# A change to a kernel

A Trainium2 kernel in raw Bass. Each change is traced through the code before it is run; then its result is given, and at the end why.

## The inputs

From the reference program:

~~~python
kernel_name = 'mk_seq_preln_d1_jaxref_r8_0c5eb3'
~~~

The reference program's inputs, by name, type and shape:

~~~text
L0_attn_x: float32 [32, 256, 128]
L0_attn_Wq: float32 [128, 128]
L0_attn_Wk: float32 [128, 128]
L0_attn_Wv: float32 [128, 128]
L0_attn_Wo: float32 [128, 128]
L0_ffn_gate_kernel: float32 [128, 16]
L0_ffn_gate_bias: float32 [16]
L0_ffn_w_gate: float32 [16, 128, 64]
L0_ffn_w_up: float32 [16, 128, 64]
L0_ffn_w_down: float32 [16, 64, 128]
L0_ffn_sw_gate: float32 [128, 128]
L0_ffn_sw_up: float32 [128, 128]
L0_ffn_sw_down: float32 [128, 128]
~~~

## The kernel

This version passes the check below. Parts that the changes do not touch are left out, as marked.

~~~python
from collections import namedtuple
from contextlib import ExitStack
import concourse.bass as bass
from concourse import mybir
F32 = mybir.dt.float32
F32R = mybir.dt.float32r
BF16 = mybir.dt.bfloat16
ALU = mybir.AluOpType
ACT = mybir.ActivationFunctionType
AX_X = mybir.AxisListType.X
P = 128
B, T, C = 32, 256, 128
H, D, W = 16, 8, 64
E, M = 16, 64
TOP_K, N_GROUP, TOPK_GROUP, ROUTE_SCALE = 4, 4, 2, 2.5
EPS = 1e-5
Q_SCALE = float(D) ** -0.5
GB = 2
NG = B // GB
TOK = GB * T
NT = TOK // P
Q = 32
NQ = T // Q
NSB = GB * NQ
HG = H // 4
KW = W + Q
NU = NSB // 2
NP = E // 2
NF = NP + 1
assert NU == NP == 8
STEPS = 8
LN1 = 0
XT = 1
QP, VP, RP = 2, 3, 4
QC = (4, 8)
QC_LOW = (4, 9)
KP = (6, 8)
KC = (7, 10)
SC = 8
TR = 9
PV = 11
OE = 14
OT, ON, OW = 14, 15, 16
LN2 = 17
XT2 = 19
LG = 24
RT = 24
CT = 27
SH = 27
FF = 28
SP_BUFS = 4
DN = 29
YE = 36
YT = 39
RING = (3, 6)
EARLY, POST, WEIGHTS, LATE = range(4)
KEY_PLACE = (EARLY, LATE)
USES = sorted([(stage % STEPS, place, stage) for place, stages in (
    (EARLY, (VP, RP, RP + 1, KP[0], YT, LG)), (LATE, (XT, QP, RP, RP + 1, KP[1], XT2, XT2 + 4)),
    (POST, (OT, OT + 4, ON, ON + 4, OW, OW + 4)), (WEIGHTS, (CT,)))
    for stage in stages])
assert len({use[:2] for use in USES}) == len(USES)
SPLIT = (VP, *KP, XT, QP, XT2, XT2 + 4, ON, ON + 4)
LOOP_FIRST, LOOP_END = 6, NG
LAST_SLOT = NG - 1 + YT // STEPS
Slot = namedtuple("Slot", "n par fixed pair")
Use = namedtuple("Use", "bank before high")
Group = namedtuple("Group", "n par fixed")
def at(slot, s, stage, stride=1, count=1):
    for k in range(count):
        d = stage + k * stride
        if d % STEPS == s:
            off = d // STEPS
            if slot.fixed and not 0 <= slot.n - off < NG:
                return None, 0
            return Group(slot.n - off, (slot.par + off) % 2, slot.fixed), k
    return None, 0
def shared_use(slot, s, place):
    def before(n, s, place):
        return [stage for m in range(n + 1) for a, b, stage in USES
                if 0 <= m - stage // STEPS < NG and (m < n or (a, b) < (s, place))]
    def counts(stages, bank):
        mine = stages[bank::2]
        return len(mine), sum(stage in SPLIT for stage in mine)
    stages = before(slot.n if slot.fixed else LOOP_FIRST + slot.par, s, place)
    bank = len(stages) % 2
    count, high = counts(stages, bank)
    if not slot.fixed:
        first, after = (counts(before(n, 0, 0), bank) for n in (LOOP_FIRST, LOOP_FIRST + 2))
        turns = slot.pair - LOOP_FIRST // 2
        count, high = turns * (after[0] - first[0]) + count, turns * (after[1] - first[1]) + high
    return Use(bank, count, high)
def slot_before(slot):
    if slot.fixed:
        return Slot(slot.n - 1, 1 - slot.par, True, None)
    return Slot(slot.n - 1, 1 - slot.par, False, slot.pair - (slot.par == 0))
def turn(g):
    return (g.n - g.par) * 8 + 16
def spread_turn(g, k):
    return 32 * (g.n * (NP // SP_BUFS) + k // SP_BUFS + 1)
CONSTS = {"ident": P, "headrow": 4, "grouprow": HG, "headcol": 32, "lower": N_GROUP * N_GROUP,
          "band": 2 * KW, "ident4": P, "spreadq": 4 * P}
CONST_AT, CONST_COLS = {}, 0
for _name, _cols in CONSTS.items():
    CONST_AT[_name] = CONST_COLS
    CONST_COLS += _cols
KEPT = CONST_AT["band"]
WQ, WK, WV, WO, GK = 0, C, 2 * C, 3 * C, 4 * C
WG = GK + E
WU = WG + NF * P
W_COLS = WU + NF * P
LOADS, FFN_LOADS = 4, 3
PREPARE = 4
ORDER_PER_SLOT = 5
ROUTING_PARTS = 18
ROUTING_PLACES = 7
def preln_block_kernel(nc, x, w_att, gate_b, w_gu, w_down, sw_down, consts, out):
    with ExitStack() as ctx:
        def sb(name, shape, dt=F32):
            return ctx.enter_context(nc.sbuf_tensor(name, shape, dt))
        def sem(name):
            return ctx.enter_context(nc.semaphore(name))
# ... lines 123 to 125 left out
        wd = sb("wd", [P, NF, C])
        band = sb("band", [P, 2, KW], BF16)
        ident4 = sb("ident4", [P, P], BF16)
# ... lines 129 to 132 left out
        X = sb("X", [P, 2, NT, C])
# ... lines 134 to 154 left out
        v_hi = sb("v_hi", [P, NT, C], F32R)
        v_lo = sb("v_lo", [P, NT, C], F32R)
        v_bd = sb("v_bd", [P, 2, NSB, HG, 2, 32])
        neg_max = sb("neg_max", [P, 2, HG])
        probs = sb("probs", [P, 2, 2, HG, KW])
        probsT = sb("probsT", [P, 2, HG, NQ, 3, Q])
        o_f = sb("o_f", [P, 2, T])
        o_rs = sb("o_rs", [P, 8, 4])
        o_n = sb("o_n", [P, 2, P])
        oT_hi = sb("oT_hi", [P, T], F32R)
        oT_lo = sb("oT_lo", [P, T], F32R)
        H2 = sb("H2", [P, 2, NT, C])
        OUT = sb("OUT", [P, 2, NT, C])
        xn2 = sb("xn2", [P, 2, C])
        x2_hi = sb("x2_hi", [P, 2, TOK], F32R)
        x2_lo = sb("x2_lo", [P, 2, TOK], F32R)
        th_r = sb("th_r", [P, NT * E])
        sc = sb("sc", [P, NT * E])
        pair = sb("pair", [P, NT * N_GROUP, 6])
        gs = sb("gs", [P, NT * N_GROUP])
# ... lines 175 to 187 left out
        cT = sb("cT", [E, TOK])
        th = sb("th", [P, TOK])
        fa = sb("fa", [P, TOK])
        gate = sb("gate", [P, 2, TOK])
        tu = sb("tu", [P, 2, TOK])
        spread = sb("spread", [P, SP_BUFS, TOK])
        hh = sb("hh", [P, 2, TOK])
        hs = sb("hs", [P, TOK])
        gate2 = sb("gate2", [P, TOK])
        y_f = sb("y_f", [P, TOK])
        spare = probsT[:, :, :, :, :, :].rearrange("p b g t c q -> p (b g t c q)")
        stage = spare[:, 0:W_COLS]
        cst_stage = spare[:, W_COLS:W_COLS + CONST_COLS - KEPT]
        weights_t = nc.dram_tensor("weights_by_expert", (2, E, TOK), F32, kind="Internal").ap()
        PS = ctx.enter_context(nc.psum_tensor("PS", [P, 8, 512], F32))
        def const(name, rows=P):
            at_ = CONST_AT[name]
            if at_ >= KEPT:
                return cst_stage[0:rows, at_ - KEPT:at_ - KEPT + CONSTS[name]]
            return cst[0:rows, at_:at_ + CONSTS[name]]
        ident = const("ident")
        headrow = const("headrow")
        grouprow = const("grouprow")
        headcol = const("headcol")
        lower = const("lower").rearrange("p (i j) -> p i j", i=N_GROUP)
        def tiles(ap):
            return ap.rearrange("p (n c) -> p n c", c=C)
        def blocks(ap):
            return ap.rearrange("p (a q) -> p a q", q=Q)
        s_w = sem("first_weights_loaded")
        s_wf = sem("ffn_weights_loaded")
        s_cst = sem("constants_ready")
        s_ones = sem("ones_beside_values")
        s_x = [sem("x_even_loaded"), sem("x_odd_loaded")]
        s_x2 = [sem("x_again_even_loaded"), sem("x_again_odd_loaded")]
        s_cp = [sem("h2_even_copied"), sem("h2_odd_copied")]
        s_st = [sem("even_stored"), sem("odd_stored")]
        s_mv1 = sem("mean_var1_ready")
        s_mv2 = sem("mean_var2_ready")
# ... lines 227 to 232 left out
        s_filled = [sem("shared0_filled"), sem("shared1_filled")]
        s_high = [sem("shared0_high_out"), sem("shared1_high_out")]
        s_taken = [sem("shared0_taken"), sem("shared1_taken")]
# ... lines 236 to 259 left out
        s_dn = sem("ffn_in_psum")
        s_y = sem("ffn_ready")
        def taken(eng, slot, s, place):
            use = shared_use(slot, s, place)
            eng.wait_ge(s_taken[use.bank], use.before + 1)
        def filled(eng, slot, s, place):
            use = shared_use(slot, s, place)
            eng.wait_ge(s_filled[use.bank], use.before + 1)
            return use.bank, PS[:, RING[use.bank], :]
        x_t = x.rearrange("(g n p) c -> g p n c", n=NT, p=P)
        out_t = out.rearrange("(g n p) c -> g p n c", n=NT, p=P)
        def run_slots(eng, body):
            for n in range(LOOP_FIRST):
                body(Slot(n, n % 2, True, None))
            with eng.Fori(LOOP_FIRST // 2, LOOP_END // 2) as pair_of_slots:
                body(Slot(pair_of_slots * 2, 0, False, pair_of_slots))
                body(Slot(pair_of_slots * 2 + 1, 1, False, pair_of_slots))
            for n in range(LOOP_END, LAST_SLOT + 1):
                body(Slot(n, n % 2, True, None))
        block = ctx.enter_context(nc.Block())
        @block.sync
        def _(sp):
            sp.dma_start(X[:, 0, :, :], x_t[0]).then_inc(s_x[0], 16)
            sp.dma_start(cst[:, :], consts[:, 0:KEPT]).then_inc(s_w, 16)
            sp.dma_start(stage[:, 0:WG], w_att).then_inc(s_w, 16)
            sp.dma_start(cst_stage, consts[:, KEPT:CONST_COLS]).then_inc(s_w, 16)
            sp.dma_start(bias_b[:, :], gate_b.partition_broadcast(P)).then_inc(s_w, 16)
            sp.dma_start(stage[:, WG:W_COLS], w_gu).then_inc(s_wf, 16)
            sp.dma_start(wd[:, 0:NP, :], w_down.rearrange("(j p) c -> p j c", p=P)).then_inc(s_wf, 16)
            sp.dma_start(wd[:, NP, :], sw_down).then_inc(s_wf, 16)
            def load_x(sl, g):
                if not (g.fixed and g.n < 2):
                    taken(sp, slot_before(sl), XT % STEPS, LATE)
                sp.dma_start(X[:, g.par, :, :], x_t[g.n]).then_inc(s_x[g.par], 16)
            def spread_out(g, k):
                for e in range(2):
                    sp.dma_start(spread[M * e:M * e + M, k % SP_BUFS, :],
                                 weights_t[g.par, 2 * k + e].partition_broadcast(M)
                                 ).then_inc(s_spread[k % SP_BUFS], 16)
            def slot(sl):
                if not (sl.fixed and not 0 < sl.n < NG):
                    load_x(sl, Group(sl.n, sl.par, sl.fixed))
                for s in range(STEPS):
                    g, _ = at(sl, s, 25)
                    if g:
                        taken(sp, slot_before(sl), (OW + 4) % STEPS, POST)
                        if not (g.fixed and g.n < 2):
                            sp.wait_ge(s_st[g.par], turn(g) - 16)
                        sp.dma_start(OUT[:, g.par, :, :], H2[:, g.par, :, :]).then_inc(s_cp[g.par], 16)
                    g, _ = at(sl, s, 12)
                    if g:
                        if not (g.fixed and g.n < 2):
                            taken(sp, slot_before(sl), (OW + 4) % STEPS, POST)
                        sp.dma_start(X2[:, g.par, :, :], x_t[g.n]).then_inc(s_x2[g.par], 16)
                    g, _ = at(sl, s, CT)
                    if g:
                        taken(sp, sl, CT % STEPS, WEIGHTS)
                        sp.dma_start(weights_t[g.par], cT[:, :]).then_inc(s_wt, 16)
                        if not (g.fixed and g.n == 0):
                            sp.wait_ge(s_h, g.n * NP)
                        sp.wait_ge(s_wt, 16 * g.n + 16)
                        for k in range(SP_BUFS):
                            spread_out(g, k)
                    g, n = at(sl, s, FF + 1, 1, NP - SP_BUFS)
                    if g:
                        sp.wait_ge(s_h, g.n * NP + n + 1)
                        spread_out(g, n + SP_BUFS)
                    g, _ = at(sl, s, YT)
                    if g:
                        taken(sp, sl, YT % STEPS, EARLY)
                        sp.dma_start(out_t[g.n], OUT[:, g.par, :, :]).then_inc(s_st[g.par], 16)
            run_slots(sp, slot)
            for par in range(2):
                sp.wait_ge(s_st[par], 16 * NG // 2)
        @block.gpsimd
        def _(pool):
            tt = nc.gpsimd.tensor_tensor
            nc.gpsimd.memset(half_neg[:, :], -0.5).then_inc(s_pool, 1)
            nc.gpsimd.memset(eps[:, :], EPS).then_inc(s_pool, 1)
            pool.wait_ge(s_pool, 2)
            def slot(sl):
                for s in range(STEPS):
                    if sl.fixed and sl.n == 0 and s == 1:
                        pool.wait_ge(s_w, 16 * LOADS)
                    g, _ = at(sl, s, LN1)
                    if g:
                        pool.wait_ge(s_mv1, g.n + 1)
                        wide = [P, NT, C]
                        tt(ve1[:, :], mv1[:, :, 1], eps[:, :], ALU.add).then_inc(s_rs1, 1)
                        tt(X[:, g.par, :, :], X[:, g.par, :, :], mv1[:, :, 0:1].broadcast_to(wide),
                           ALU.subtract).then_inc(s_xc, 1)
# ... lines 351 to 407 left out
        def _(act):
            def copy(dst, src, **kw):
                return nc.scalar.activation(dst, src, ACT.Copy, **kw)
            act.wait_ge(s_w, 16 * LOADS)
            copy(w_hi[:, 0:WG], stage[:, 0:WG]).then_inc(s_cst, 1)
            def slot(sl):
                for s in range(STEPS):
# ... lines 415 to 418 left out
                    if sl.fixed and sl.n == 0 and s == PREPARE:
                        act.wait_ge(s_wf, 16 * FFN_LOADS)
                        act.wait_ge(s_cst, 2)
                        copy(w_hi[:, WG:W_COLS], stage[:, WG:W_COLS]).then_inc(s_cst, 1)
                    g, b = at(sl, s, OE, 4, GB)
                    if g:
                        act.wait_ge(s_o_ps, g.n * GB + b + 1)
                        copy(o_f[:, :, :], PS[:, 2, :].rearrange("p (j q) -> p j q", j=2)).then_inc(s_o, 1)
                    g, _ = at(sl, s, VP)
                    if g:
                        side, bank = filled(act, sl, s, EARLY)
                        copy(v_hi[:, :, :], tiles(bank)).then_inc(s_high[side], 1)
                    def keys(b):
                        g, _ = at(sl, s, KP[b])
                        if g:
                            side, bank = filled(act, sl, s, KEY_PLACE[b])
                            if not (g.fixed and g.n == 0 and b == 0):
                                act.wait_ge(s_k_hi, g.n * GB + b)
                            copy(kr_hi[:, :], bank[:, 0:T]).then_inc(s_high[side], 1)
                    keys(0)
                    g, _ = at(sl, s, LG)
                    if g:
                        side, bank = filled(act, sl, s, EARLY)
                        nc.scalar.activation(th_r[:, :], bank[:, 0:NT * E], ACT.Tanh,
                                             scale=0.5).then_inc(s_taken[side], 1)
                    g, k = at(sl, s, FF, 1, NP)
                    if g:
                        act.wait_ge(s_g, g.n * NF + k + 2)
                        nc.scalar.activation(th[:, :], PS[:, 4, :], ACT.Tanh, scale=0.5).then_inc(s_th, 1)
                        copy(gate[:, k % 2, :], PS[:, 4, :]).then_inc(s_gate, 1)
                    g, b = at(sl, s, ON, 4, GB)
                    if g:
                        side, bank = filled(act, sl, s, POST)
                        copy(oT_hi[:, :], bank[:, 0:T]).then_inc(s_high[side], 1)
                    g, _ = at(sl, s, CT)
                    if g:
                        side, bank = filled(act, sl, s, WEIGHTS)
                        if not (g.fixed and g.n == 0):
                            act.wait_ge(s_wt, 16 * g.n)
                        copy(cT[:, :], bank[0:E, :], scale=0.5).then_inc(s_taken[side], 1)
                    g, _ = at(sl, s, SH)
                    if g:
                        act.wait_ge(s_g, g.n * NF + 1)
                        if not (g.fixed and g.n == 0):
                            act.wait_ge(s_fa, g.n)
                        nc.scalar.activation(th[:, :], PS[:, 4, :], ACT.Tanh, scale=0.5).then_inc(s_th, 1)
                    keys(1)
                    g, _ = at(sl, s, QP)
                    if g:
                        if not (g.fixed and g.n == 0):
                            act.wait_ge(s_q_hi, g.n * GB)
                        side, bank = filled(act, sl, s, LATE)
                        copy(qr_hi[:, :], bank, scale=Q_SCALE).then_inc(s_high[side], 1)
                    g, _ = at(sl, s, XT)
                    if g:
                        side, bank = filled(act, sl, s, LATE)
                        copy(xT_hi[:, :], bank).then_inc(s_high[side], 1)
                    g, b = at(sl, s, XT2, 4, GB)
                    if g:
                        side, bank = filled(act, sl, s, LATE)
                        copy(x2_hi[:, g.par, T * b:T * b + T], bank[:, 0:T]).then_inc(s_high[side], 1)
                    g, u = at(sl, s, SC, 1, NU)
                    if g:
                        j0 = Q if u % 4 == 0 else 0
                        if u >= 2 or not (g.fixed and g.n == 0):
                            act.wait_ge(s_pt, g.n * NU + u - 1)
                        for tt in range(2):
                            act.wait_ge(s_m, 2 * (g.n * NU + u) + tt + 1)
                            for a in range(HG):
                                ins = nc.scalar.activation(
# ... lines 489 to 491 left out
                    for b in range(GB):
# ... lines 493 to 495 left out
                        if pair_ == 0:
                            if b == 0:
                                taken(act, sl, QP % STEPS, LATE)
                            if not (g.fixed and g.n == 0):
                                act.wait_ge(s_s, 2 * ((g.n - 1) * NU + 4 * b + 4))
                        for a in (2 * pair_, 2 * pair_ + 1):
                            ins = copy(q_hi[:, NQ * b:NQ * b + NQ, a, :],
# ... lines 503 to 505 left out
                    for b in range(GB):
                        g, _ = at(sl, s, KC[b])
                        if g:
                            taken(act, sl, KP[b] % STEPS, KEY_PLACE[b])
                            if not (g.fixed and g.n == 0):
                                act.wait_ge(s_s, 2 * ((g.n - 1) * NU + 4 * b + 4))
                            for a in range(HG):
                                ins = copy(k_hi[:, a, T * b:T * b + T], kr_hi[:, :].bitcast(F32),
                                           scale=grouprow[:, a:a + 1])
                            ins.then_inc(s_k_hi, 1)
                    g, _ = at(sl, s, YE)
                    if g:
                        act.wait_ge(s_dn, g.n + 1)
                        copy(y_f[:, :], PS[:, 7, :]).then_inc(s_y, 1)
            run_slots(act, slot)
        @block.vector
        def _(dve):
            v_ = nc.vector
            v_.memset(zero_bf[:, :], 0.0)
            v_.memset(cum[:, :, :, :], 0.0)
            order = {"before": 0, "done": 0}
            def link(sl, ins):
                order["done"] += 1
                ins.then_inc(s_dve, 1)
                loop = 0 if sl.fixed else (sl.n - LOOP_FIRST) * ORDER_PER_SLOT
                dve.wait_ge(s_dve, order["before"] + loop + order["done"])
            def split_low(dst, src, high):
                return v_.tensor_tensor(dst, src, high.bitcast(F32), ALU.subtract)
            def high_out(sl, s, place):
                use = shared_use(sl, s, place)
                dve.wait_ge(s_high[use.bank], use.high + 1)
                return use.bank, PS[:, RING[use.bank], :]
            def stats(sl, src, n, st, mv):
                for a in range(n):
                    ins = v_.bn_stats(st[:, a, :], src[:, a, :])
                link(sl, ins)
                v_.memset(holder[:, :], 0.0)
                for a in range(n):
                    ins = v_.bn_aggr(mv[:, a, :], st[:, a, :])
                return ins
# ... lines 546 to 624 left out
            def slot(sl):
# ... lines 626 to 628 left out
                for s in range(STEPS):
                    if sl.fixed and sl.n == 0 and s == 1:
                        dve.wait_ge(s_w, 16 * LOADS)
                        v_.tensor_copy(spreadq[:, :, :], const("spreadq").rearrange("p (a k) -> p a k", a=4))
                        v_.tensor_copy(band[:, :, :], const("band").rearrange("p (a k) -> p a k", a=2))
                        v_.tensor_copy(ident4[:, :], const("ident4"))
                        dve.wait_ge(s_cst, 1)
                        v_.tensor_tensor(w_lo[:, 0:WG], stage[:, 0:WG], w_hi[:, 0:WG].bitcast(F32),
                                         ALU.subtract).then_inc(s_cst, 1)
                    if sl.fixed and sl.n == 0 and s == PREPARE:
                        dve.wait_ge(s_cst, 3)
                        v_.tensor_tensor(w_lo[:, WG:W_COLS], stage[:, WG:W_COLS], w_hi[:, WG:W_COLS].bitcast(F32),
                                         ALU.subtract).then_inc(s_cst, 1)
                        dve.wait_ge(s_cst, 4)
                    g, u = at(sl, s, TR, 1, NU)
                    if g:
                        b, t0 = u // 4, 2 * (u % 4)
                        dve.wait_ge(s_p, 2 * (g.n * NU + u + 1))
                        c0 = 1 if u % 4 == 0 else 0
                        for tt in range(2):
# ... lines 649 to 654 left out
                    if g:
                        side, bank = high_out(sl, s, EARLY)
                        split_low(v_lo[:, :, :], tiles(bank), v_hi[:, :, :]).then_inc(s_taken[side], 1)
                    def keys(b):
                        g, _ = at(sl, s, KP[b])
                        if g:
                            side, bank = high_out(sl, s, KEY_PLACE[b])
                            if not (g.fixed and g.n == 0 and b == 0):
                                dve.wait_ge(s_k_lo, HG * (g.n * GB + b))
                            split_low(kr_lo[:, :], bank[:, 0:T], kr_hi[:, :]).then_inc(s_taken[side], 1)
                    g, _ = at(sl, s, YT)
                    if g:
                        side, bank = filled(dve, sl, s, EARLY)
                        dve.wait_ge(s_cp[g.par], turn(g))
                        v_.tensor_tensor(OUT[:, g.par, :, :], tiles(bank), OUT[:, g.par, :, :],
                                         ALU.add).then_inc(s_taken[side], 1)
                    keys(0)
                    def values(place, a):
                        side, bank = filled(dve, sl, s, place)
                        v_.tensor_tensor(v_bd[:, g.par, a:a + 13:4, :, 0, :],
                                         bank.rearrange("p (n g f) -> p n g f", g=HG, f=32),
                                         headcol.unsqueeze(1).unsqueeze(1).broadcast_to([P, NT, HG, 32]),
                                         ALU.mult).then_inc(s_taken[side], 1)
                    g, half = at(sl, s, RP, 1, 2)
                    if g:
                        values(EARLY, 2 * half)
                    g, _ = at(sl, s, LN1)
                    if g:
                        dve.wait_ge(s_x[g.par], turn(g))
                        stats(sl, X[:, g.par, :, :], NT, st1, mv1).then_inc(s_mv1, 1)
                    routing(sl, s, 1)
                    g, k = at(sl, s, FF, 1, NP)
                    if g:
                        dve.wait_ge(s_th, g.n * NF + k + 2)
                        dve.wait_ge(s_u, g.n * NF + k + 2)
                        v_.scalar_tensor_tensor(tu[:, k % 2, :], th[:, :], 1.0, PS[:, 5, :], ALU.add,
                                                ALU.mult).then_inc(s_tu, 1)
# ... lines 692 to 694 left out
                    for tt in range(2):
                        if g:
                            j0 = Q if u % 4 == 0 else 0
                            if not (g.fixed and g.n == 0 and u == 0):
                                dve.wait_ge(s_p, 2 * (g.n * NU + u) + tt - 1)
                            dve.wait_ge(s_s, 2 * (g.n * NU + u) + tt + 1)
                            src = PS[:, tt, 0:HG * KW].rearrange("p (g k) -> p g k", g=HG)
                            v_.tensor_reduce(neg_max[:, tt, :], src[:, :, j0:KW],
                                             AX_X, ALU.max, negate=True).then_inc(s_m, 1)
                        routing(sl, s, 4 + tt)
                    g, b = at(sl, s, LN2, 4, GB)
# ... lines 706 to 708 left out
                    g, b = at(sl, s, OT, 4, GB)
                    if g:
                        side, bank = filled(dve, sl, s, POST)
                        o_t = bank.rearrange("p (a k v d) -> p a k v d", k=2, v=4, d=D)
                        link(sl, v_.reciprocal(o_rs[:, :, :], o_t[:, :, 1, :, 0]))
                        v_.tensor_tensor(o_n[:, :, :].rearrange("p n (a v d) -> p (n a) v d", v=4, d=D),
                                         o_t[:, :, 0, :, :],
                                         o_rs[:, :, :].unsqueeze(3).broadcast_to([P, 8, 4, D]),
                                         ALU.mult).then_inc(s_taken[side], 1)
                    g, b = at(sl, s, ON, 4, GB)
                    if g:
                        side, bank = high_out(sl, s, POST)
                        split_low(oT_lo[:, :], bank[:, 0:T], oT_hi[:, :]).then_inc(s_taken[side], 1)
                    g, b = at(sl, s, OW, 4, GB)
                    if g:
                        side, bank = filled(dve, sl, s, POST)
                        dve.wait_ge(s_x2[g.par], turn(g))
                        if b == 0 and not (g.fixed and g.n < 2):
                            dve.wait_ge(s_cp[g.par], turn(g) - 16)
                        v_.tensor_tensor(H2[:, g.par, 2 * b:2 * b + 2, :], tiles(bank[:, 0:T]),
                                         X2[:, g.par, 2 * b:2 * b + 2, :], ALU.add).then_inc(s_taken[side], 1)
                    g, _ = at(sl, s, SH)
                    if g:
                        f = g.n * NF + 1
                        dve.wait_ge(s_th, f)
                        v_.scalar_tensor_tensor(fa[:, :], th[:, :], 1.0, PS[:, 4, :], ALU.add,
                                                ALU.mult).then_inc(s_fa, 1)
                        dve.wait_ge(s_fa, g.n + 1)
                        dve.wait_ge(s_u, f)
                        v_.scalar_tensor_tensor(hs[:, :], fa[:, :], 0.5, PS[:, 5, :], ALU.mult,
                                                ALU.mult).then_inc(s_tu, 1)
# ... lines 740 to 745 left out
                    if g:
                        if not (g.fixed and g.n == 0):
                            dve.wait_ge(s_q_lo, g.n * 8)
                        side, bank = high_out(sl, s, LATE)
                        v_.scalar_tensor_tensor(qr_lo[:, :], bank, Q_SCALE, qr_hi[:, :].bitcast(F32),
                                                ALU.mult, ALU.subtract).then_inc(s_taken[side], 1)
                    g, _ = at(sl, s, XT)
                    if g:
                        side, bank = high_out(sl, s, LATE)
                        split_low(xT_lo[:, :], bank, xT_hi[:, :]).then_inc(s_taken[side], 1)
                    g, b = at(sl, s, XT2, 4, GB)
                    if g:
# ... lines 758 to 768 left out
        def _(pe):
            mm = nc.tensor.matmul
            def exact3(dst, l_hi, l_lo, r_hi, r_lo):
                mm(dst, l_hi, r_hi, start=True, stop=False)
                mm(dst, l_lo, r_hi, start=False, stop=False)
                return mm(dst, l_hi, r_lo, start=False, stop=True)
            def w2(n, cols=C):
                return w_hi[:, n:n + cols], w_lo[:, n:n + cols]
            pe.wait_ge(s_w, 16 * LOADS)
            def gate_up(g, j, f):
                if not (g.fixed and g.n == 0 and f == 0):
                    pe.wait_ge(s_tu, g.n * NF + f)
                x2 = x2_hi[:, g.par, :], x2_lo[:, g.par, :]
                if g.fixed and g.n == 0 and f == 0:
                    pe.wait_ge(s_cst, 4)
                    pe.wait_ge(s_wf, 16 * FFN_LOADS)
                if not (g.fixed and g.n * NP + f <= 1):
                    pe.wait_ge(s_gate, g.n * NP + max(f - 1, 0))
                exact3(PS[:, 4, :], *w2(WG + P * j), *x2).then_inc(s_g, 1)
                exact3(PS[:, 5, :], *w2(WU + P * j), *x2).then_inc(s_u, 1)
            def slot(sl):
                for s in range(STEPS):
# ... lines 791 to 816 left out
                    def free(place):
                        use = shared_use(sl, s, place)
                        if not (sl.fixed and use.before == 0):
                            pe.wait_ge(s_taken[use.bank], use.before)
                        return use.bank, PS[:, RING[use.bank], :]
                    def keys(b):
                        g, _ = at(sl, s, KP[b])
                        if g:
                            side, bank = free(KEY_PLACE[b])
                            r = slice(T * b, T * b + T)
                            exact3(bank[:, 0:T], *w2(WK), xT_hi[:, r], xT_lo[:, r]).then_inc(s_filled[side], 1)
                    keys(0)
                    g, _ = at(sl, s, VP)
                    if g:
                        side, bank = free(EARLY)
                        for n in range(NT):
                            r = slice(P * n, P * n + P)
                            ins = exact3(bank[:, r], xT_hi[:, r], xT_lo[:, r], *w2(WV))
                        ins.then_inc(s_filled[side], 1)
                    def values(place, a):
                        side, bank = free(place)
                        if a == 0:
                            taken(pe, sl, VP % STEPS, EARLY)
                        mm(bank, spreadq[:, a, :], v_hi[:, :, :], start=True, stop=False)
                        mm(bank, spreadq[:, a, :], v_lo[:, :, :], start=False, stop=True).then_inc(s_filled[side], 1)
                    g, half = at(sl, s, RP, 1, 2)
                    if g:
                        values(EARLY, 2 * half)
                    g, _ = at(sl, s, LG)
                    if g:
                        side, bank = free(EARLY)
                        taken(pe, slot_before(sl), (XT2 + 4) % STEPS, LATE)
                        for n in range(NT):
                            r = slice(P * n, P * n + P)
                            ins = exact3(bank[:, E * n:E * n + E], x2_hi[:, g.par, r], x2_lo[:, g.par, r],
                                         *w2(GK, E))
                        ins.then_inc(s_filled[side], 1)
                    g, _ = at(sl, s, YT)
                    if g:
                        side, bank = free(EARLY)
                        pe.wait_ge(s_y, g.n + 1)
                        for n in range(NT):
                            ins = nc.tensor.transpose(bank[:, P * n:P * n + P], y_f[:, P * n:P * n + P], ident)
                        ins.then_inc(s_filled[side], 1)
                    g, k = at(sl, s, FF, 1, NP)
                    if g:
                        gate_up(g, k, k + 1)
                    g, u = at(sl, s, SC, 1, NU)
                    if g:
                        if u == 0:
                            pe.wait_ge(s_q_hi, g.n * GB + 1)
                            pe.wait_ge(s_q_lo, g.n * 8 + 4)
                            pe.wait_ge(s_k_hi, g.n * GB + 1)
                            pe.wait_ge(s_k_lo, HG * (g.n * GB + 1))
                        if u == NU // 2:
                            pe.wait_ge(s_q_hi, g.n * GB + 2)
                            pe.wait_ge(s_q_lo, g.n * 8 + 8)
                            pe.wait_ge(s_k_hi, g.n * GB + 2)
                            pe.wait_ge(s_k_lo, HG * (g.n * GB + 2))
                        j0 = Q if u % 4 == 0 else 0
                        for tt in range(2):
                            if not (g.fixed and g.n == 0 and u == 0):
                                pe.wait_ge(s_p, 2 * (g.n * NU + u) + tt - 1)
                            t = 2 * (u % 4) + tt
                            dst = PS[:, tt, 0:HG * KW].rearrange("p (g k) -> p g k", g=HG)
                            mm(dst[:, :, j0:KW], ident4[:, :],
                               band[:, int(t == 0), j0:KW].unsqueeze(1).broadcast_to([P, HG, KW - j0]),
                               start=True, stop=False, skip_group_check=True)
                            nk = min(KW, (t + 1) * Q)
                            q1 = (u // 4) * T + (t + 1) * Q
                            for ql, kl in ((q_hi, k_hi), (q_lo, k_hi), (q_hi, k_lo)):
                                ins = mm(dst[:, :, KW - nk:KW],
                                         ql[:, q1 // Q - 1, :, :].rearrange("p v q -> p (v q)"),
                                         kl[:, :, q1 - nk:q1], start=False, stop=(kl is k_lo), skip_group_check=True)
                            ins.then_inc(s_s, 1)
                    g, b = at(sl, s, OT, 4, GB)
                    if g:
                        side, bank = free(POST)
                        pe.wait_ge(s_o, g.n * GB + b + 1)
                        for n in range(4):
                            half, j = divmod(n, 2)
                            ins = nc.tensor.transpose(bank[:, P * n:P * n + P], o_f[:, j, P * half:P * half + P], ident)
                        ins.then_inc(s_filled[side], 1)
                    g, b = at(sl, s, ON, 4, GB)
                    if g:
                        side, bank = free(POST)
                        taken(pe, sl, (s - 1) % STEPS, POST)
                        for half in range(2):
                            ins = nc.tensor.transpose(bank[:, P * half:P * half + P], o_n[:, half, :], ident)
                        ins.then_inc(s_filled[side], 1)
                    g, b = at(sl, s, OW, 4, GB)
                    if g:
                        side, bank = free(POST)
                        taken(pe, slot_before(sl) if s == 0 else sl, (s - 1) % STEPS, POST)
                        for half in range(2):
                            r = slice(P * half, P * half + P)
                            ins = exact3(bank[:, r], oT_hi[:, r], oT_lo[:, r], *w2(WO))
                        ins.then_inc(s_filled[side], 1)
                    g, _ = at(sl, s, CT)
                    if g:
                        side, bank = free(WEIGHTS)
                        pe.wait_ge(s_cb, g.n + 1)
                        for n in range(NT):
                            ins = nc.tensor.transpose(bank[0:E, P * n:P * n + P], comb[:, n, :], ident)
                        ins.then_inc(s_filled[side], 1)
                    g, _ = at(sl, s, SH)
                    if g:
# ... lines 924 to 929 left out
                    if g:
                        side, bank = free(LATE)
                        taken(pe, sl, XT % STEPS, LATE)
                        exact3(bank, *w2(WQ), xT_hi[:, :], xT_lo[:, :]).then_inc(s_filled[side], 1)
                    g, b = at(sl, s, XT2, 4, GB)
                    if g:
                        side, bank = free(LATE)
                        pe.wait_ge(s_xn2, g.n * GB + b + 1)
                        for n in range(2):
                            ins = nc.tensor.transpose(bank[:, P * n:P * n + P], xn2[:, n, :], ident)
                        ins.then_inc(s_filled[side], 1)
                    g, _ = at(sl, s, XT)
                    if g:
                        side, bank = free(LATE)
                        pe.wait_ge(s_xn1, g.n + 1)
                        for n in range(NT):
                            ins = nc.tensor.transpose(bank[:, P * n:P * n + P], X[:, g.par, n, :], ident)
                        ins.then_inc(s_filled[side], 1)
                    g, k = at(sl, s, DN, 1, NP)
                    if g:
                        if k == 0 and not (g.fixed and g.n == 0):
                            pe.wait_ge(s_y, g.n)
                        pe.wait_ge(s_h, g.n * NP + k + 1)
                        if k == 1:
                            pe.wait_ge(s_tu, g.n * NF + 1)
                            mm(PS[:, 7, :], wd[:, NP, :], hs[:, :], start=False, stop=False)
                        ins = mm(PS[:, 7, :], wd[:, k, :], hh[:, k % 2, :], start=(k == 0), stop=(k == NP - 1))
                        if k == NP - 1:
                            ins.then_inc(s_dn, 1)
            run_slots(pe, slot)
def kernel(**inputs):
    import numpy as np
    import concourse.bacc as _bacc
    from concourse import mybir as _mybir
    from concourse.bass_utils import run_bass_kernel_spmd as _run
    a = {k[3:]: np.asarray(v) for k, v in inputs.items()}
# ... lines 966 to 969 left out
    def put(name, value):
        cst[:value.shape[0], CONST_AT[name]:CONST_AT[name] + CONSTS[name]] = value.reshape(value.shape[0], -1)
# ... lines 972 to 979 left out
    put("ident4", np.tile(np.eye(Q), 4))
    put("lower", np.tile((np.arange(N_GROUP)[None, :] < np.arange(N_GROUP)[:, None]).reshape(1, -1), (P, 1)))
# ... lines 982 to 991 left out
    args = [nc.dram_tensor(k, v.shape, _mybir.dt.from_np(v.dtype), kind="ExternalInput").ap()
            for k, v in arrays.items()]
    out = nc.dram_tensor("out", (B * T, C), _mybir.dt.float32, kind="ExternalOutput").ap()
# ... lines 995 to 998 left out
~~~

## The check

Each version is built for the chip and then run in the instruction-level simulator with its race detector on. The run must end, and the outputs must be finite and agree with the reference within bounds. A version can fail by a data race, a semaphore race, a deadlock, NaN or inf, wrong values, a read of memory that it has not written, or a refusal by the build. The simulator fills memory that was never written with NaN and refuses most reads of bytes that still belong to an earlier tile.

## Change 1, to the kernel above

~~~diff
--- before.py
+++ after.py
@@ -50,19 +50,18 @@
 FF = 28
 SP_BUFS = 4
 DN = 29
-YE = 36
-YT = 39
+YE = 37
 RING = (3, 6)
 EARLY, POST, WEIGHTS, LATE = range(4)
 KEY_PLACE = (EARLY, LATE)
 USES = sorted([(stage % STEPS, place, stage) for place, stages in (
-    (EARLY, (VP, RP, RP + 1, KP[0], YT, LG)), (LATE, (XT, QP, RP, RP + 1, KP[1], XT2, XT2 + 4)),
+    (EARLY, (VP, RP, RP + 1, KP[0], LG)), (LATE, (XT, QP, RP, RP + 1, KP[1], XT2, XT2 + 4)),
     (POST, (OT, OT + 4, ON, ON + 4, OW, OW + 4)), (WEIGHTS, (CT,)))
     for stage in stages])
 assert len({use[:2] for use in USES}) == len(USES)
-SPLIT = (VP, *KP, XT, QP, XT2, XT2 + 4, ON, ON + 4)
+SPLIT = (VP, *KP, XT, QP, XT2, XT2 + 4)
 LOOP_FIRST, LOOP_END = 6, NG
-LAST_SLOT = NG - 1 + YT // STEPS
+LAST_SLOT = NG - 1 + YE // STEPS
 Slot = namedtuple("Slot", "n par fixed pair")
 Use = namedtuple("Use", "bank before high")
 Group = namedtuple("Group", "n par fixed")
@@ -109,7 +108,7 @@
 WG = GK + E
 WU = WG + NF * P
 W_COLS = WU + NF * P
-LOADS, FFN_LOADS = 4, 3
+LOADS, FFN_LOADS = 4, 4
 PREPARE = 4
 ORDER_PER_SLOT = 5
 ROUTING_PARTS = 18
@@ -161,8 +160,8 @@
         o_f = sb("o_f", [P, 2, T])
         o_rs = sb("o_rs", [P, 8, 4])
         o_n = sb("o_n", [P, 2, P])
-        oT_hi = sb("oT_hi", [P, T], F32R)
-        oT_lo = sb("oT_lo", [P, T], F32R)
+        oT = sb("oT", [P, T])
+        wo = sb("wo", [P, C])
         H2 = sb("H2", [P, 2, NT, C])
         OUT = sb("OUT", [P, 2, NT, C])
         xn2 = sb("xn2", [P, 2, C])
@@ -194,7 +193,6 @@
         hh = sb("hh", [P, 2, TOK])
         hs = sb("hs", [P, TOK])
         gate2 = sb("gate2", [P, TOK])
-        y_f = sb("y_f", [P, TOK])
         spare = probsT[:, :, :, :, :, :].rearrange("p b g t c q -> p (b g t c q)")
         stage = spare[:, 0:W_COLS]
         cst_stage = spare[:, W_COLS:W_COLS + CONST_COLS - KEPT]
@@ -214,6 +212,10 @@
             return ap.rearrange("p (n c) -> p n c", c=C)
         def blocks(ap):
             return ap.rearrange("p (a q) -> p a q", q=Q)
+        def blocks2(ap):
+            return ap.rearrange("p (c q) -> p c q", q=Q)
+        def blocks3(ap):
+            return ap.rearrange("p g (c q) -> p g c q", q=Q)
         s_w = sem("first_weights_loaded")
         s_wf = sem("ffn_weights_loaded")
         s_cst = sem("constants_ready")
@@ -282,6 +284,7 @@
             sp.dma_start(X[:, 0, :, :], x_t[0]).then_inc(s_x[0], 16)
             sp.dma_start(cst[:, :], consts[:, 0:KEPT]).then_inc(s_w, 16)
             sp.dma_start(stage[:, 0:WG], w_att).then_inc(s_w, 16)
+            sp.dma_start(wo[:, :], w_att[:, WO:WO + C]).then_inc(s_wf, 16)
             sp.dma_start(cst_stage, consts[:, KEPT:CONST_COLS]).then_inc(s_w, 16)
             sp.dma_start(bias_b[:, :], gate_b.partition_broadcast(P)).then_inc(s_w, 16)
             sp.dma_start(stage[:, WG:W_COLS], w_gu).then_inc(s_wf, 16)
@@ -324,9 +327,9 @@
                     if g:
                         sp.wait_ge(s_h, g.n * NP + n + 1)
                         spread_out(g, n + SP_BUFS)
-                    g, _ = at(sl, s, YT)
-                    if g:
-                        taken(sp, sl, YT % STEPS, EARLY)
+                    g, _ = at(sl, s, YE)
+                    if g:
+                        sp.wait_ge(s_y, g.n + 1)
                         sp.dma_start(out_t[g.n], OUT[:, g.par, :, :]).then_inc(s_st[g.par], 16)
             run_slots(sp, slot)
             for par in range(2):
@@ -449,7 +452,7 @@
                     g, b = at(sl, s, ON, 4, GB)
                     if g:
                         side, bank = filled(act, sl, s, POST)
-                        copy(oT_hi[:, :], bank[:, 0:T]).then_inc(s_high[side], 1)
+                        copy(oT[:, :], bank[:, 0:T]).then_inc(s_taken[side], 1)
                     g, _ = at(sl, s, CT)
                     if g:
                         side, bank = filled(act, sl, s, WEIGHTS)
@@ -513,10 +516,6 @@
                                 ins = copy(k_hi[:, a, T * b:T * b + T], kr_hi[:, :].bitcast(F32),
                                            scale=grouprow[:, a:a + 1])
                             ins.then_inc(s_k_hi, 1)
-                    g, _ = at(sl, s, YE)
-                    if g:
-                        act.wait_ge(s_dn, g.n + 1)
-                        copy(y_f[:, :], PS[:, 7, :]).then_inc(s_y, 1)
             run_slots(act, slot)
         @block.vector
         def _(dve):
@@ -662,12 +661,12 @@
                             if not (g.fixed and g.n == 0 and b == 0):
                                 dve.wait_ge(s_k_lo, HG * (g.n * GB + b))
                             split_low(kr_lo[:, :], bank[:, 0:T], kr_hi[:, :]).then_inc(s_taken[side], 1)
-                    g, _ = at(sl, s, YT)
-                    if g:
-                        side, bank = filled(dve, sl, s, EARLY)
+                    g, _ = at(sl, s, YE)
+                    if g:
+                        dve.wait_ge(s_dn, g.n + 1)
                         dve.wait_ge(s_cp[g.par], turn(g))
-                        v_.tensor_tensor(OUT[:, g.par, :, :], tiles(bank), OUT[:, g.par, :, :],
-                                         ALU.add).then_inc(s_taken[side], 1)
+                        v_.tensor_tensor(OUT[:, g.par, :, :], tiles(PS[:, 7, :]), OUT[:, g.par, :, :],
+                                         ALU.add).then_inc(s_y, 1)
                     keys(0)
                     def values(place, a):
                         side, bank = filled(dve, sl, s, place)
@@ -715,10 +714,6 @@
                                          o_t[:, :, 0, :, :],
                                          o_rs[:, :, :].unsqueeze(3).broadcast_to([P, 8, 4, D]),
                                          ALU.mult).then_inc(s_taken[side], 1)
-                    g, b = at(sl, s, ON, 4, GB)
-                    if g:
-                        side, bank = high_out(sl, s, POST)
-                        split_low(oT_lo[:, :], bank[:, 0:T], oT_hi[:, :]).then_inc(s_taken[side], 1)
                     g, b = at(sl, s, OW, 4, GB)
                     if g:
                         side, bank = filled(dve, sl, s, POST)
@@ -851,13 +846,6 @@
                             ins = exact3(bank[:, E * n:E * n + E], x2_hi[:, g.par, r], x2_lo[:, g.par, r],
                                          *w2(GK, E))
                         ins.then_inc(s_filled[side], 1)
-                    g, _ = at(sl, s, YT)
-                    if g:
-                        side, bank = free(EARLY)
-                        pe.wait_ge(s_y, g.n + 1)
-                        for n in range(NT):
-                            ins = nc.tensor.transpose(bank[:, P * n:P * n + P], y_f[:, P * n:P * n + P], ident)
-                        ins.then_inc(s_filled[side], 1)
                     g, k = at(sl, s, FF, 1, NP)
                     if g:
                         gate_up(g, k, k + 1)
@@ -879,8 +867,11 @@
                                 pe.wait_ge(s_p, 2 * (g.n * NU + u) + tt - 1)
                             t = 2 * (u % 4) + tt
                             dst = PS[:, tt, 0:HG * KW].rearrange("p (g k) -> p g k", g=HG)
-                            mm(dst[:, :, j0:KW], ident4[:, :],
-                               band[:, int(t == 0), j0:KW].unsqueeze(1).broadcast_to([P, HG, KW - j0]),
+                            first, step = (Q, Q) if t == 0 else (j0 + Q, Q) if j0 else (0, 2 * Q)
+                            hidden = slice(first // Q, KW // Q, step // Q)
+                            mm(blocks3(dst)[:, :, hidden, :], ident4[:, :],
+                               blocks2(band[:, int(t == 0), :])[:, hidden, :].unsqueeze(1).broadcast_to(
+                                   [P, HG, len(range(3)[hidden]), Q]),
                                start=True, stop=False, skip_group_check=True)
                             nk = min(KW, (t + 1) * Q)
                             q1 = (u // 4) * T + (t + 1) * Q
@@ -908,9 +899,11 @@
                     if g:
                         side, bank = free(POST)
                         taken(pe, slot_before(sl) if s == 0 else sl, (s - 1) % STEPS, POST)
+                        if g.fixed and g.n == 0 and b == 0:
+                            pe.wait_ge(s_wf, 16 * FFN_LOADS)
                         for half in range(2):
                             r = slice(P * half, P * half + P)
-                            ins = exact3(bank[:, r], oT_hi[:, r], oT_lo[:, r], *w2(WO))
+                            ins = mm(bank[:, r], oT[:, r], wo[:, :], start=True, stop=True)
                         ins.then_inc(s_filled[side], 1)
                     g, _ = at(sl, s, CT)
                     if g:
@@ -952,8 +945,13 @@
                         pe.wait_ge(s_h, g.n * NP + k + 1)
                         if k == 1:
                             pe.wait_ge(s_tu, g.n * NF + 1)
-                            mm(PS[:, 7, :], wd[:, NP, :], hs[:, :], start=False, stop=False)
-                        ins = mm(PS[:, 7, :], wd[:, k, :], hh[:, k % 2, :], start=(k == 0), stop=(k == NP - 1))
+                            for n in range(NT):
+                                r = slice(P * n, P * n + P)
+                                mm(PS[:, 7, r], hs[:, r], wd[:, NP, :], start=False, stop=False, skip_group_check=True)
+                        for n in range(NT):
+                            r = slice(P * n, P * n + P)
+                            ins = mm(PS[:, 7, r], hh[:, k % 2, r], wd[:, k, :], start=(k == 0 and n == 0),
+                                     stop=(k == NP - 1), skip_group_check=True)
                         if k == NP - 1:
                             ins.then_inc(s_dn, 1)
             run_slots(pe, slot)
~~~

### Trace

1. Hunks in order.
 - Constants: `YE = 37`, `YT` removed, USES drops `YT` from EARLY, SPLIT drops `ON, ON + 4`, LAST_SLOT uses YE.
 - `LOADS, FFN_LOADS = 4, 4`.
 - SBUF: `oT_hi`/`oT_lo` (F32R) become `oT` (F32); `wo` [128,128] added; `y_f` removed.
 - Helpers `blocks2`, `blocks3`.
 - sync: `wo` load on `s_wf`; the store waits for `s_y` at YE.
 - scalar: ON copies to `oT` and increments `s_taken`; the YE copy is removed.
 - vector: YT becomes YE, reading PSUM bank 7 and incrementing `s_y`; the ON split is removed.
 - tensor: YT transposes removed; the band matmul in banks 0/1 covers only `hidden` blocks; OW is one matmul with `oT` and `wo`; DN is flipped, with two matmuls per k into bank 7.

2. `LAST_SLOT`: 37 // 8 = 4 and 39 // 8 = 4, so it stays 15 + 4 = 19. The last group's YE falls in slot 19, s = 5, inside the run.

3. Do the loads count right? `s_w` gets cst, stage, cst_stage and bias_b: four, 64. `s_wf` gets wo, w_gu, w_down and sw_down: four, 64. The waits `16 * FFN_LOADS` ask for 64. The first reader of `wo`, OW of group 0, has `pe.wait_ge(s_wf, 16 * FFN_LOADS)`. That closes it.

4. `oT`: ACT writes it at ON and increments `s_taken`; PE's OW waits with `taken(pe, ..., (s - 1) % STEPS, POST)`. For b = 1, ACT overwrites `oT` after `filled` of ON+4, whose transposes PE issues after the OW matmuls of b = 0. The Trainium skill's TensorE page says matmuls start and complete in program order, so the old reads are finished. Operands are F32 from SBUF, output F32 in PSUM: legal.

5. Band matmul. KW // Q = 3 blocks. For t = 0, first = 32 and step = 32: blocks 1 and 2; the products cover block 2. For t = 1, j0 = 32, first = 64: block 2; products cover blocks 1 and 2. For t >= 2, first = 0 and step = 64: blocks 0 and 2; products cover all three. Is an uncovered block read with stale data? The Trainium skill's PSUM page says the first matmul clears written bits over the whole 2 KiB bank, so block 1 is overwritten by the first product and then accumulated. For t = 0 block 0 stays unwritten, and `src[:, :, j0:KW]` skips it. The values are sound.

6. DN. `start=(k == 0 and n == 0)` clears bank 7 once; the n = 1 matmul of k = 0 finds clear bits and overwrites; later ones add. `hs` goes in at k = 1 after `s_tu`. The result is [token, channel], as `tiles(PS[:, 7, :])` expects. DVE reads after `s_dn`; the next group's k = 0 waits `s_y >= g.n`, now raised by that DVE add. DVE's YE is at slot n+4, s = 5; DN k = 7 is at slot n+4, s = 4, so this wait has no cycle.

7. `OUT`: copied in at stage 25 (`s_cp`), added at YE, stored after `s_y >= g.n + 1`. The copy for g.n waits `s_st[g.par] >= turn(g) - 16`, the store of group n-2 in slot n+2, s = 5, ahead of the copy in slot n+3. Ordered.

8. Shared ring. Uses per steady slot: EARLY 5, LATE 7, POST 6, WEIGHTS 1, total 19, formerly 20. Does an odd count break the bank choice in the loop? One loop turn is two slots, 38 uses, which is even, and each bank gets 19 per turn. Slots from 3 on are steady (largest stage 27, 27 // 8 = 3), so the counts for `LOOP_FIRST + par` repeat by turn. The `s_filled`/`s_taken` counts hold.

9. SPLIT and `s_high`. `sum(stage in SPLIT for stage in mine)` goes by stage number alone. SPLIT is now (3, 6, 8, 1, 2, 19, 23), since `XT2 = 19`. ON is 15, so ON + 4 = 19 as well. Is the POST use (3, POST, 19) still counted as split? Yes: 19 is in SPLIT through XT2. Yet the new ON line is `copy(oT[:, :], bank[:, 0:T]).then_inc(s_taken[side], 1)`, with no `s_high` increment. Before the change both uses at stage 19 incremented it. Each ON + 4 now overcounts `high` by one on its bank.

10. Numbers, global use index and bank = index % 2.
 - Slot 0: XT 0, QP 1, VP 2, RP 3, 4, RP+1 5, 6, KP0 7.
 - Slot 1: KP1 8, XT 9, QP 10, VP 11, RP 12, 13, RP+1 14, 15, KP0 16, OT 17, ON 18.
 - Slot 2: OW 19, KP1 20, XT 21, OT+4 22, QP 23, VP 24, ON+4 25, XT2 26, RP 27, OW+4 28, RP 29, RP+1 30, 31, KP0 32, OT 33, ON 34, XT2+4 35.
 - Slot 3 begins LG 36, OW 37, KP1 38, XT 39.
 The first ON+4 is index 25, bank 1. True split uses on bank 1 before 35: indices 1, 7, 9, 11, 21, 23, six of them. The formula counts seven.

11. The use at 35 (XT2+4, slot 2, s = 7): ACT's copy raises `s_high[1]` to 7. A `high_out` there asks for `use.high + 1` = 8. The body of the DVE's XT2 branch is left out, so the wait is shown on a fully printed place too: XT, index 39, bank 1, slot 3, s = 1. `side, bank = high_out(sl, s, LATE)` asks for 8 + 1 = 9, while true increments through this XT number 8.

12. Can a later increment rescue it? The next `s_high[1]` increment needs another bank-1 split use, which ACT copies only after `filled`; PE fills it only after `pe.wait_ge(s_taken[use.bank], use.before)`, and that includes the use on which DVE stands. DVE's `s_taken` increment comes after the blocked wait. DVE, PE and ACT therefore wait in a ring on every schedule.

13. Weighing. Steps 3 to 7 found no race, stale read or illegal operand met before this. The hang arrives with the first groups, by slot 3 at the latest, before any output is stored and before the loop begins at slot 6. The forecast is a deadlock on `s_high[1]`, because the ON + 4 use shares stage number 19 with XT2 and is still counted as split.

Verdict before the run: it deadlocks (chance of passing: 3 in 100).

### Result

The version deadlocked.

~~~text
DeadlockException: Deadlock detected!
simulate(): machine quiescent with 45 timeline(s) still parked — deadlock:
  core 0 I-1749: parked on SemWait { wait: SyncWait { sync_type: semaphore, id: 120, ant_name: Some("shared0_filled"), wait_mode: sem_ge_imm, wait_value: Some(19), wait_reg: None }, receive_overhead_ns: 8 }
  core 0 I-3341: parked on SemWait { wait: SyncWait { sync_type: semaphore, id: 123, ant_name: Some("shared1_high_out"), wait_mode: sem_ge_imm, wait_value: Some(8), wait_reg: None }, receive_overhead_ns: 7 }
  core 0 I-510: parked on SemWait { wait: SyncWait { sync_type: semaphore, id: 112, ant_name: Some("mean_var1_ready"), wait_mode: sem_ge_imm, wait_value: Some(4), wait_reg: None }, receive_overhead_ns: 35 }
[cut]
~~~

## Trying a fix

Steps 9 to 11 found it. `shared1_high_out` at 8 is step 11's wait at index 35, group 0's XT2+4; `shared0_filled` at 19 is index 36 (LG, 18 before it), and `mean_var1_ready` at 4 is group 3's LN1, both behind it. The list is cut.

~~~diff
--- before.py
+++ after.py
@@ -77,9 +77,9 @@
 def shared_use(slot, s, place):
     def before(n, s, place):
-        return [stage for m in range(n + 1) for a, b, stage in USES
+        return [b != POST and stage in SPLIT for m in range(n + 1) for a, b, stage in USES
                 if 0 <= m - stage // STEPS < NG and (m < n or (a, b) < (s, place))]
     def counts(stages, bank):
         mine = stages[bank::2]
-        return len(mine), sum(stage in SPLIT for stage in mine)
+        return len(mine), sum(mine)
     stages = before(slot.n if slot.fixed else LOOP_FIRST + slot.par, s, place)
     bank = len(stages) % 2
~~~

Stage 19 is the only stage in SPLIT that POST also uses, so excluding POST leaves just the uses whose copy raises `s_high`. At index 35 the count becomes six and the wait seven. List lengths, and so banks and `before`, stay the same; the loop's `high` increments use the same corrected list. The remaining risk is a fault past slot 2, which the deadlock hid, in bank 7, `OUT` or left-out lines; the printed orderings look closed. Chance of passing: 88 in 100.

The patched version passed the check.

The run confirms that the check now ends and agrees with the reference; the patched version was not run on a chip. The patch cures the fault: it corrects the count and gives up neither overlap nor any part of the change. The wait at index 35 was placed in left-out lines by inference. No other stage in SPLIT doubles as a POST use. No run tested the flipped DN or the thinned band alone.

## Why change 1 failed

The rule comes from the code: `high_out` waits for `use.high + 1`, so `high` must equal the true number of earlier `s_high` increments on that bank. In the first kernel both uses at stage 19 raised it, so a test by stage number alone was right. A chip would hang too (not run): the next increment of `s_high[1]` comes only behind the blocked wait, as step 12 says.

The trace in hindsight. The forecast was right. Step 9 decided it, by noticing that 19 stands for both XT2 and ON + 4; steps 10 and 11 turned that into a wait that can be counted, and their use numbers and six true splits recount.

A detail of step 1 is false and leaves the forecast untouched. Step 1 says `two matmuls per k` for DN, but `NT = TOK // P` is 512 // 128 = 4, so each k issues four matmuls into bank 7, and k = 1 issues four more for `hs`. Step 6 accordingly names only n = 1, where n = 1, 2 and 3 all find clear bits at k = 0; its conclusion stands. Step 5's `The values are sound` also relied on the contents of `band`, which are not printed; the failing run ended too early to test them, and the patched version, which leaves that hunk alone, agrees with the reference.

To carry over. When a use stops raising a semaphore whose wait values are computed from a list of stage numbers, check whether another use has the same number and keeps the old one counted, then recount the first wait after it.
